# A change to a kernel

A Trainium2 kernel in raw Bass. Each change is traced through the code before it is run; then its result is given, and at the end why.

## The inputs

From the reference program:

~~~python
kernel_name = 'mk_vit_tower_d1_tok_img512_r4_0a3ec5'
~~~

The reference program's inputs, by name, type and shape:

~~~text
x: float32 [64, 3, 224, 224]
L0_tok_w: float32 [128, 768]
L0_tok_b: float32 [128]
L0_attn_Wq: float32 [512, 128]
L0_attn_Wkv: float32 [1024, 128]
L0_attn_Wo: float32 [128, 512]
L0_ffn_router_w: float32 [11, 128]
L0_ffn_W1: float32 [6, 128, 341]
L0_ffn_b1: float32 [6, 341]
L0_ffn_W2: float32 [6, 341, 128]
L0_ffn_b2: float32 [6, 128]
~~~

## The kernel

This version passes the check below. Parts that the changes do not touch are left out, as marked.

~~~python
import concourse.bass as bass
from concourse import mybir
from contextlib import ExitStack
P = 128
F32 = mybir.dt.float32
F32R = mybir.dt.float32r
U32 = mybir.dt.uint32
I32 = mybir.dt.int32
ALU = mybir.AluOpType
ACT = mybir.ActivationFunctionType
AX = mybir.AxisListType
IMAGES, CHANNELS, SIDE, PATCH = 64, 3, 224, 16
GRID = SIDE // PATCH
PLACES = GRID * GRID
D = 128
K_PATCH = CHANNELS * PATCH * PATCH
KT = K_PATCH // P
ROWS8 = P // PATCH
HEADS, DH = 8, 64
PAIRS = HEADS // 2
EXPERTS, FF, PARTS = 6, 341, 11
FT = -(-EXPERTS * FF // P)
FPAD = FT * P
FEW = EXPERTS // 2
FT_FEW = -(-FEW * FF // P)
EPS = 1e-5
MASKED = -1000000.0
TILES = PLACES * IMAGES // P
HALF_W = GRID // 2
CHUNKS = TILES // HALF_W
BODY = 2 * HALF_W
AHEAD = 3
PACK = AHEAD + 1
BEHIND = 2
START = BEHIND + 1
TURNS = (TILES - PACK - START) // BODY
HALVES = 2
SUMS = GRID - 1
IPAIRS = IMAGES // 2
PT = 2 * PLACES
HP = PLACES // 2
class Tile:
    def __init__(self, turn, k):
        self.turn, self.k = turn, k
    def plus(self, d):
        return Tile(self.turn, self.k + d)
    def count(self, per, extra):
        return self.turn * (per * BODY) + (per * self.k + extra)
    def looped(self):
        return not isinstance(self.turn, int)
    def real(self):
        return self.looped() or 0 <= self.k < TILES
def norms(n):
    first, second = n.plus(AHEAD).real(), n.plus(-1).real()
    return slice(0 if first else 1, 2 if second else 1)
def until(eng, sem, value):
    if not isinstance(value, int) or value > 0:
        eng.wait_ge(sem, value)
def steps(eng, step):
    for n in range(-PACK, START):
        step(Tile(0, n))
    with eng.Fori(0, TURNS) as turn:
        for n in range(START, START + BODY):
            step(Tile(turn, n))
    for n in range(START + TURNS * BODY, TILES + BEHIND):
        step(Tile(0, n))
class Pair:
    def __init__(self, turn, k):
        self.turn, self.k = turn, k
    def plus(self, d):
        return Pair(self.turn, self.k + d)
    def count(self, per, extra):
        return self.turn * (2 * per) + (per * self.k + extra)
    def number(self):
        return self.k if isinstance(self.turn, int) else None
    def first(self):
        return self.number() == 0
    def last(self):
        return self.number() == IPAIRS - 1
def pairs(eng, pair):
    for k in range(2):
        pair(Pair(0, k))
    with eng.Fori(0, (IPAIRS - 4) // 2) as turn:
        for k in range(2, 4):
            pair(Pair(turn, k))
    for k in range(IPAIRS - 2, IPAIRS):
        pair(Pair(0, k))
def build(nc, x, tok_w, tok_b, wq, wkv, wo, router_w, w1, b1, w2, b2, part_w, out):
    h1_dram = nc.dram_tensor("h1_dram", (IMAGES, PLACES, D), F32, kind="Internal").ap()
    ctx = ExitStack()
    with ctx:
        def sb(name, shape, dt=F32, at=ctx):
            return at.enter_context(nc.sbuf_tensor(name, shape, dt))
        def sem(name):
            return ctx.enter_context(nc.semaphore(name))
        z2T = sb("z2T", [P, IMAGES, PLACES])
        w1_raw = sb("w1_raw", [P, FPAD])
        w2_raw = sb("w2_raw", [P, FT, D])
        ident = sb("ident", [P, P])
        b1_rows = sb("b1_rows", [FT, P])
        b1_col = sb("b1_col", [P, FT])
        b2_sb = sb("b2_sb", [EXPERTS, D])
        router_sb = sb("router_sb", [PARTS, D])
        routerT = sb("routerT", [P, PARTS])
        part_sb = sb("part_sb", [PARTS, EXPERTS])
        eps = sb("eps", [P, 1])
        onehot = sb("onehot", [EXPERTS, FPAD])
# ... lines 108 to 115 left out
        wq_raw = sb("wq_raw", [P, PAIRS, D], at=one)
        wk_raw = sb("wk_raw", [P, PAIRS, D], at=one)
        wv_raw = sb("wv_raw", [P, PAIRS, D], at=one)
        wo_raw = sb("wo_raw", [P, HEADS * DH], at=one)
# ... lines 120 to 158 left out
        ew = sb("ew", [EXPERTS, IMAGES], at=two)
        ew_unit = sb("ew_unit", [P, FT, IMAGES], at=two)
        b2w = sb("b2w", [P, IMAGES], at=two)
        late_w = sb("late_w", [1, 2], at=two)
        late_used = sb("late_used", [1, 1], I32, at=two)
        ewp = sb("ewp", [P, 2, FT, 2], at=two)
# ... lines 165 to 174 left out
        bank = [ctx.enter_context(nc.psum_tensor(f"bank{i}", [P, 512], F32)) for i in range(8)]
        xT_ps = bank[0:2]
        wide = bank[2:4]
        s_ps, t_ps, y_ps, h_ps = bank[4:8]
        tw_in, bias_in, attn_w_in, mlp_w_in = sem("tw_in"), sem("bias_in"), sem("attn_w_in"), sem("mlp_w_in")
        x_in = [sem("x_in0"), sem("x_in1")]
        consts, zeroed, prep_pe, prep_ev, prep_hi = \
            sem("consts"), sem("zeroed"), sem("prep_pe"), sem("prep_ev"), sem("prep_hi")
        packed = sem("packed")
        xT_ready, xT_done = sem("xT_ready"), sem("xT_done")
        proj_ready, h0_done = sem("proj_ready"), sem("h0_done")
        stats_done = [sem("stats1_done"), sem("stats2_done")]
        moments_done, log_done, guess_done = sem("moments_done"), sem("log_done"), sem("guess_done")
        newton = sem("newton")
        z_ready, zT_ready, zT_done, zT_lo_done = \
            sem("z_ready"), sem("zT_ready"), sem("zT_done"), sem("zT_lo_done")
        kq_ready, kq_done = sem("kq_ready"), sem("kq_done")
        vw_ready, vw_done = sem("vw_ready"), sem("vw_done")
        s_ready, masked, max_done, shifted, exp_done, sum_done, inv_done, p_ready = \
            sem("s_ready"), sem("masked"), sem("max_done"), sem("shifted"), sem("exp_done"), \
            sem("sum_done"), sem("inv_done"), sem("p_ready")
        pT_ready, pT_done, pv_ready, h1_done = sem("pT_ready"), sem("pT_done"), sem("pv_ready"), sem("h1_done")
        h1_saved = [sem("h1_saved0"), sem("h1_saved1")]
        z2_ready, z2T_ready, z2T_done = sem("z2_ready"), sem("z2T_ready"), sem("z2T_done")
        route_vec, route_pe, route_act, route_pool = \
            sem("route_vec"), sem("route_pe"), sem("route_act"), sem("route_pool")
        w_hi_done, w_lo_done = sem("w_hi_done"), sem("w_lo_done")
        row_summed, second_gate = sem("row_summed"), sem("second_gate")
        zp_hi_done, zp_ready = sem("zp_hi_done"), sem("zp_ready")
        up_ready, gelu_done, gw_hi_done, gw_ready, down_done = \
            sem("up_ready"), sem("gelu_done"), sem("gw_hi_done"), sem("gw_ready"), sem("down_done")
        late_vec, late_known, ewp_ready = sem("late_vec"), sem("late_known"), sem("ewp_ready")
        yT_done, o_ready, o_done = sem("yT_done"), sem("o_ready"), sem("o_done")
        h1_loaded = [sem("h1_loaded0"), sem("h1_loaded1")]
        o_saved = [sem("o_saved0"), sem("o_saved1")]
        block = ctx.enter_context(nc.Block())
        def load_x(eng, r, half):
            for a in range(2):
                src = x[:, :, bass.ds((2 * r + a) * PATCH, PATCH), half * HALF_W * PATCH:(half + 1) * HALF_W * PATCH]
                src = src.rearrange("b c y w -> b c y w")
                for c in range(CHANNELS):
                    eng.dma_start(xbuf[a * IMAGES:(a + 1) * IMAGES, half, c * PATCH:(c + 1) * PATCH, :],
                                  src[:, c, :, :]).then_inc(x_in[half], 16)
        X_DMAS = 2 * CHANNELS * 16
        def by_use(eng, mlp):
            used = eng.value_load(late_used[0:1, 0:1], min_val=0, max_val=1)
            with eng.If(used < 1):
                mlp(FT_FEW)
            with eng.Else():
                mlp(FT)
        @block.sync
        def _(sp):
            load_x(sp, 0, 0)
            sp.wait_ge(attn_w_in, 4 * 16)
            load_x(sp, 0, 1)
            def save_h1(m):
                sp.wait_ge(h1_done, m.count(1, 1))
                r2 = m.k // GRID * 2
                w = m.k % GRID
                for a in range(2):
                    place = m.turn * (2 * GRID) + ((r2 + a) * GRID + w)
                    sp.dma_start(h1_dram[:, bass.ds(place, 1), :].rearrange("b o d -> b (o d)"),
                                 h1[a * IMAGES:(a + 1) * IMAGES, m.k % 2, :]).then_inc(h1_saved[m.k % 2], 16)
            def step(n):
                m = n.plus(AHEAD)
                if m.real() and m.k % HALF_W == HALF_W - 1 and (m.looped() or m.k + BODY < TILES):
                    sp.wait_ge(packed, m.count(2, 2))
                    load_x(sp, m.turn + (m.k // BODY + 1), m.k // HALF_W % 2)
                if n.plus(-1).real():
                    save_h1(n.plus(-1))
            steps(sp, step)
            for k in range(2):
                sp.wait_ge(h1_saved[k], 32 * TILES // 2)
            def load_h1(j):
                if j.number() not in (0, 1):
                    sp.wait_ge(o_done, j.count(1, -1))
                for b in range(2):
                    img = j.count(2, b)
                    sp.dma_start(h1_in[:, j.k % 2, 2 * b:2 * b + 2, :],
                                 h1_dram[bass.ds(img, 1), :, :].rearrange("o (p a) d -> (o p) a d", a=2)
                                 ).then_inc(h1_loaded[j.k % 2], 16)
            def save(j):
                sp.wait_ge(o_done, j.count(1, 1))
                for b in range(2):
                    img = j.count(2, b)
                    sp.dma_start(out[bass.ds(img, 1), :, :].rearrange("o (p a) d -> (o p) a d", a=2),
                                 o_sb[:, j.k % 2, 2 * b:2 * b + 2, :]).then_inc(o_saved[j.k % 2], 16)
            def pair(j):
                load_h1(j)
                if not j.first():
                    save(j.plus(-1))
                if j.last():
                    save(j)
            pairs(sp, pair)
            for k in range(2):
                sp.wait_ge(o_saved[k], 32 * IPAIRS // 2)
        @block.gpsimd
        def _(pool):
            pool.memset(ident[:, :], 0.0).then_inc(zeroed, 1)
            pool.memset(mask[:, :, :], 3.0e38).then_inc(zeroed, 1)
            pool.memset(eps[:, :], EPS).then_inc(consts, 1)
            pool.memset(b1_rows[:, :], 0.0).then_inc(zeroed, 1)
            pool.memset(w1_raw[:, EXPERTS * FF:FPAD], 0.0).then_inc(zeroed, 1)
            pool.memset(w2_raw[:, FT - 1, :], 0.0).then_inc(zeroed, 1)
            pool.wait_ge(zeroed, 5)
            pool.affine_select(out=ident[:, :], in_=ident[:, :], compare_op=ALU.not_equal, fill=1.0,
                               base=0, pattern=[[-1, P]], channel_multiplier=1).then_inc(consts, 1)
            for a in range(2):
                pool.wait_ge(consts, 2 + a)
                m = mask[a * IMAGES:(a + 1) * IMAGES, :, :]
                pool.affine_select(out=m, in_=m, compare_op=ALU.is_ge, fill=MASKED, base=0,
                                   pattern=[[0, HEADS], [-1, IMAGES]], channel_multiplier=1).then_inc(consts, 1)
            pool.wait_ge(consts, 4)
            pool.memset(onehot[:, :], 1.0).then_inc(route_pool, 1)
            pool.iota(places[:, :], pattern=[[1, PARTS]], base=0, channel_multiplier=0,
                      allow_small_or_imprecise_dtypes=True).then_inc(route_pool, 1)
            pool.wait_ge(route_pool, 2)
            pool.affine_select(out=onehot[:, :], in_=onehot[:, :], compare_op=ALU.is_ge, fill=0.0, base=0,
                               pattern=[[1, FPAD]], channel_multiplier=-FF).then_inc(route_pool, 1)
            pool.wait_ge(route_pool, 3)
            pool.affine_select(out=onehot[:, :], in_=onehot[:, :], compare_op=ALU.is_ge, fill=0.0, base=FF - 1,
                               pattern=[[-1, FPAD]], channel_multiplier=FF).then_inc(route_pool, 1)
            pool.memset(late_expert[:, :], 1.0).then_inc(route_pool, 1)
            pool.wait_ge(route_pool, 5)
            pool.affine_select(out=late_expert[:, :], in_=late_expert[:, :], compare_op=ALU.is_ge, fill=0.0,
                               base=-FEW, pattern=[[0, 1]], channel_multiplier=1).then_inc(route_pool, 1)
            def step(n):
                b = n.k % 2
                if n.real():
                    pool.wait_ge(max_done, n.count(1, 1))
                    pool.tensor_tensor(sm[:, b, :, :], sm[:, b, :, :],
                                       smax[:, b, :].unsqueeze(2).to_broadcast([P, HEADS, IMAGES]),
                                       ALU.subtract).then_inc(shifted, 1)
                if n.real():
                    pool.wait_ge(inv_done, n.count(1, 1))
                    pool.tensor_tensor(pe_[:, b, :, :], pe_[:, b, :, :],
                                       sinv[:, b, :].unsqueeze(2).to_broadcast([P, HEADS, IMAGES]),
                                       ALU.mult).then_inc(p_ready, 1)
            steps(pool, step)
# ... lines 314 to 316 left out
            pool.wait_ge(w_hi_done, 1)
            pool.tensor_tensor(w1_lo[:, :], w1_raw[:, :], w1_hi[:, :].bitcast(F32), ALU.subtract).then_inc(w_lo_done, 1)
            pool.wait_ge(w_hi_done, 2)
            pool.tensor_tensor(w2_lo[:, :, :], w2_raw[:, :, :], w2_hi[:, :, :].bitcast(F32), ALU.subtract).then_inc(w_lo_done, 1)
            def mlp(tiles):
                def weigh(j, t):
                    pool.wait_ge(gelu_done, j.count(tiles, t + 1))
                    if not (j.first() and t < 4):
                        pool.wait_ge(down_done, j.count(tiles, t - 3))
                    if t == 0:
                        pool.wait_ge(ewp_ready, j.count(1, 1))
                    pool.tensor_tensor(gw_hi[:, t % 4, :].rearrange("p (b s) -> p b s", b=2),
                                       g[:, t % 4, :].rearrange("p (b s) -> p b s", b=2),
                                       ewp[:, j.k % 2, t, :].unsqueeze(2).to_broadcast([P, 2, PLACES]),
                                       ALU.mult).then_inc(gw_hi_done, 1)
                def pair(j):
                    for t in range(tiles):
                        weigh(j, t)
                pairs(pool, pair)
            pool.wait_ge(late_known, 1)
            by_use(pool, mlp)
        @block.scalar
        def _(act):
            act.dma_start(tw_raw[:, :], tok_w).then_inc(tw_in, 16)
            act.dma_start(tok_bias[:, :], tok_b.partition_broadcast(P)).then_inc(bias_in, 16)
            for dst, src in ((wq_raw, wq), (wk_raw, wkv[0:HEADS * DH, :]), (wv_raw, wkv[HEADS * DH:2 * HEADS * DH, :])):
                act.dma_start(dst[:, :, :], src.rearrange("(t p) j -> p t j", p=P)).then_inc(attn_w_in, 16)
            act.dma_start(wo_raw[:, :], wo).then_inc(attn_w_in, 16)
            act.wait_ge(zeroed, 5)
            act.wait_ge(x_in[0], X_DMAS)
            full = (FT - 1) * P
            rest = EXPERTS * FF - full
            act.dma_start(w1_raw[:, 0:EXPERTS * FF].rearrange("p (e f) -> p e f", e=EXPERTS),
                          w1.rearrange("e d f -> d e f")).then_inc(mlp_w_in, 16)
            w2_rows = w2.rearrange("e f d -> (e f) d")
            act.dma_start(w2_raw[:, 0:FT - 1, :], w2_rows[0:full, :].rearrange("(t p) d -> p t d", p=P)).then_inc(mlp_w_in, 16)
            act.dma_start(w2_raw[0:rest, FT - 1, :], w2_rows[full:full + rest, :]).then_inc(mlp_w_in, 16)
            b1_flat = b1.rearrange("e f -> (e f)")
            act.dma_start(b1_rows[0:FT - 1, :], b1_flat[0:full].rearrange("(t p) -> t p", p=P)).then_inc(mlp_w_in, 16)
            act.dma_start(b1_rows[FT - 1:FT, 0:rest], b1_flat[full:full + rest].rearrange("(o p) -> o p", o=1)).then_inc(mlp_w_in, 16)
            act.dma_start(b2_sb[:, :], b2).then_inc(mlp_w_in, 16)
            act.dma_start(router_sb[:, :], router_w).then_inc(mlp_w_in, 16)
            act.dma_start(part_sb[:, :], part_w).then_inc(mlp_w_in, 16)
            nc.scalar.preload_act_table_set("natural_log_exp_and_others")
            for i in range(2):
                act.wait_ge(prep_pe, i + 1)
                act.activation(twT[:, 3 * i:3 * i + 3, :], bank[i][:, 0:3 * P].rearrange("p (k e) -> p k e", e=D),
                               ACT.Copy).then_inc(prep_ev, 1)
            for q in range(2):
                act.wait_ge(prep_pe, 4 + q)
                act.activation(qk_hi[:, q, :, :], bank[4 + q][:, :].rearrange("p (k e) -> p k e", e=D),
                               ACT.Copy, scale=DH ** -0.5).then_inc(prep_hi, 1)
            def guess_rstd(n):
                w = norms(n)
                act.wait_ge(moments_done, n.count(1, AHEAD + 1))
                act.activation(lnv[:, w, :], moments[:, w, 1:2], ACT.Ln, bias=eps[:, 0:1]).then_inc(log_done, 1)
                act.wait_ge(log_done, n.count(1, AHEAD + 1))
                act.activation(guess[:, w, :], lnv[:, w, :], ACT.Exp, scale=-0.5).then_inc(guess_done, 1)
            def take_x(m, h):
                act.wait_ge(xT_ready, m.count(2, h + 1))
                until(act, proj_ready, m.count(1, 0))
                act.activation(xT[:, h, :, :], xT_ps[h][:, 0:3 * P].rearrange("p (k t) -> p k t", t=P),
                               ACT.Copy).then_inc(xT_done, 1)
            def take_vw(n, a):
                act.wait_ge(vw_ready, n.count(2, a + 1))
                if a == 0:
                    until(act, pv_ready, n.count(1, -1))
                act.activation(vw[:, n.k % 2, a, :, :], wide[a][:, :].rearrange("p (t f) -> p t f", f=D),
                               ACT.Copy).then_inc(vw_done, 1)
            def take_kq(m, i):
                act.wait_ge(kq_ready, m.count(2, i + 1))
                if i == 0:
                    until(act, s_ready, m.count(1, 0))
                act.activation(kq[:, 2 * i:2 * i + 2, :, :],
                               wide[i % 2][:, :].rearrange("p (h a t) -> p h a t", a=2, t=P),
                               ACT.Copy).then_inc(kq_done, 1)
# ... lines 393 to 426 left out
            steps(act, step)
            act.wait_ge(mlp_w_in, 8 * 16)
            act.wait_ge(p_ready, TILES)
            act.wait_ge(h1_saved[0], 32 * TILES // 2)
            act.wait_ge(h1_saved[1], 32 * TILES // 2)
            act.activation(w1_hi[:, :], w1_raw[:, :], ACT.Copy).then_inc(w_hi_done, 1)
            act.activation(w2_hi[:, :, :], w2_raw[:, :, :], ACT.Copy).then_inc(w_hi_done, 1)
            act.wait_ge(route_vec, 3)
            act.activation(gate[:, 1, 0:PARTS], gate[:, 0, 0:PARTS], ACT.Exp, bias=gate[:, 2, 8:9]).then_inc(route_act, 1)
            def mlp(tiles):
                def gelu(j, t):
                    act.wait_ge(up_ready, j.count(tiles, t + 1))
                    if not (j.first() and t < 4):
                        act.wait_ge(gw_ready, j.count(tiles, t - 3))
                    act.activation(g[:, t % 4, :], bank[t % 4][:, 0:PT], ACT.Gelu,
                                   bias=b1_col[:, t:t + 1]).then_inc(gelu_done, 1)
                def split_z(j):
                    until(act, up_ready, j.count(tiles, -tiles))
                    act.activation(zp_hi[:, j.k % 2, :],
                                   z2T[:, bass.ds(j.count(2, 0), 2), :].rearrange("p b t -> p (b t)"),
                                   ACT.Copy).then_inc(zp_hi_done, 1)
                def take_y(j):
                    act.wait_ge(down_done, j.count(tiles, tiles))
                    if not j.first():
                        act.wait_ge(o_ready, j.count(1, 0))
                    for b in range(2):
                        act.activation(yT[:, j.k % 2, b * PLACES:(b + 1) * PLACES],
                                       bank[4 + j.k % 2][:, b * PLACES:(b + 1) * PLACES], ACT.Identity,
                                       bias=b2p[:, j.k % 2, b:b + 1]).then_inc(yT_done, 1)
                def pair(j):
                    for t in range(tiles):
                        gelu(j, t)
                        if t == 1 and not j.last():
                            split_z(j.plus(1))
                        if t == 3 and not j.first():
                            take_y(j.plus(-1))
                    if j.last():
                        take_y(j)
                pairs(act, pair)
            act.activation(zp_hi[:, 0, :], z2T[:, 0:2, :].rearrange("p b t -> p (b t)"), ACT.Copy).then_inc(zp_hi_done, 1)
            act.wait_ge(route_vec, 19)
            act.wait_ge(late_known, 1)
            act.wait_ge(prep_ev, 9)
            by_use(act, mlp)
        @block.tensor
        def _(pe):
            def mm3(o, a_hi, a_lo, b_hi, b_lo, start, stop):
                pe.matmul(o, a_hi, b_hi, start=start, stop=False)
                pe.matmul(o, a_lo, b_hi, start=False, stop=False)
                return pe.matmul(o, a_hi, b_lo, start=False, stop=stop)
            pe.wait_ge(consts, 4)
            pe.wait_ge(tw_in, 16)
            for i in range(2):
                for k in range(3):
                    mm = pe.transpose(bank[i][:, k * P:(k + 1) * P], tw_raw[:, (3 * i + k) * P:(3 * i + k + 1) * P], ident[:, :])
                mm.then_inc(prep_pe, 1)
            pe.wait_ge(attn_w_in, 4 * 16)
            for t in range(PAIRS):
                mm = pe.transpose(bank[2][:, t * P:(t + 1) * P], wo_raw[:, t * P:(t + 1) * P], ident[:, :])
            mm.then_inc(prep_pe, 1)
            for q in range(2):
                for t in range(PAIRS):
                    r = slice(q * DH, (q + 1) * DH)
                    mm = pe.matmul(bank[4 + q][:, t * P:(t + 1) * P], wk_raw[r, t, :], wq_raw[r, t, :], start=True, stop=True)
                mm.then_inc(prep_pe, 1)
            pe.wait_ge(prep_ev, 5)
            for q in range(2):
                for t in range(PAIRS):
                    r = slice(q * DH, (q + 1) * DH)
                    mm = pe.matmul(bank[6 + q][:, t * P:(t + 1) * P], wv_raw[r, t, :], woT[r, t, :], start=True, stop=True)
                mm.then_inc(prep_pe, 1)
            pe.wait_ge(prep_ev, 7)
            def turn_x(m, h):
                pe.wait_ge(packed, m.count(2, h + 1))
                until(pe, xT_done, m.count(2, h - 1))
                for k in range(3):
                    row = (3 * h + k) * ROWS8
                    mm = pe.transpose(xT_ps[h][:, k * P:(k + 1) * P],
                                      patch[:, m.k % 2, row:row + ROWS8, :].rearrange("p r c -> p (r c)"), ident[:, :])
                mm.then_inc(xT_ready, 1)
            def project(m, h):
                pe.wait_ge(xT_done, m.count(2, h + 1))
                if h == 0:
                    until(pe, h0_done, m.count(1, 0))
                    until(pe, z2T_done, m.count(2, -2 * 5))
                for k in range(h * KT // 2, (h + 1) * KT // 2):
                    mm = pe.matmul(h_ps[:, 0:D], xT[:, h, k % 3, :], twT[:, k, :], start=(k == 0), stop=(k == KT - 1))
                if h == 1:
                    mm.then_inc(proj_ready, 1)
            def turn_z(m):
                pe.wait_ge(z_ready, m.count(1, 1))
                until(pe, h1_done, m.count(1, -3))
                pe.transpose(y_ps[:, 0:P], z[:, m.k % 2, :], ident[:, :]).then_inc(zT_ready, 1)
            def keys(m, i):
# ... lines 521 to 527 left out
                for q in range(2):
                    mm = mm3(wide[i % 2][:, q * 2 * P:(q + 1) * 2 * P], qk_hi[:, q, i, :], qk_lo[:, q, i, :],
                             zT_hi[:, :, :].rearrange("p a t -> p (a t)"), zT_lo[:, :, :].rearrange("p a t -> p (a t)"),
                             True, True)
                mm.then_inc(kq_ready, 1)
            def values(n, a):
                if n.k % 2 == 0:
                    pe.wait_ge(kq_done, n.count(2, a + 3))
                else:
                    pe.wait_ge(vw_done, n.count(2, a - 1))
                lhs = zT[:, n.k % HALF_W, a * IMAGES:(a + 1) * IMAGES]
                for q in range(2):
                    mm = pe.matmul(wide[a][q * IMAGES:(q + 1) * IMAGES, :], lhs, vo[:, q, :, :], start=True, stop=True)
                mm.then_inc(vw_ready, 1)
            def scores(n):
                pe.wait_ge(kq_done, n.count(2, 4 - n.k % 2 * 2))
                until(pe, masked, n.count(1, 0))
                for a in range(2):
                    t = slice(a * IMAGES, (a + 1) * IMAGES)
                    mm = pe.matmul(s_ps[t, :], zT[:, n.k % HALF_W, t], kq[:, :, n.k % 2, t], start=True, stop=True)
                mm.then_inc(s_ready, 1)
            def turn_p(m):
                pe.wait_ge(p_ready, m.count(1, 1))
                until(pe, pT_done, m.count(1, 0))
                for t in range(PAIRS):
                    mm = pe.transpose(t_ps[:, t * P:(t + 1) * P], pe_[:, m.k % 2, 2 * t:2 * t + 2, :].rearrange("p h k -> p (h k)"), ident[:, :])
                mm.then_inc(pT_ready, 1)
            def mix(m, h):
                if h == 0:
# ... lines 557 to 565 left out
                if h == 1:
                    mm.then_inc(pv_ready, 1)
            def turn_z2(m):
                pe.wait_ge(z2_ready, m.count(1, 1))
                h0_seen = m.count(1, 6) if m.looped() else min(m.k + 6, TILES)
                pe.wait_ge(h0_done, h0_seen)
                pe.transpose(h_ps[:, 0:P], z2[:, m.k % 2, :], ident[:, :]).then_inc(z2T_ready, 1)
# ... lines 573 to 607 left out
            steps(pe, step)
            pe.wait_ge(mlp_w_in, 8 * 16)
            pe.wait_ge(vw_done, 2 * TILES)
            pe.transpose(bank[3][:, 0:FT], b1_rows[:, :], ident[0:FT, 0:FT])
            pe.transpose(bank[3][:, 64:64 + PARTS], router_sb[:, :], ident[0:PARTS, 0:PARTS]).then_inc(prep_pe, 1)
            pe.wait_ge(prep_ev, 9)
            pe.wait_ge(route_vec, 1)
            pe.wait_ge(z2T_done, 2 * TILES)
            pe.matmul(bank[6][0:IMAGES, 0:PARTS], zsum[:, :], routerT[:, :], start=True, stop=True).then_inc(route_pe, 1)
            pe.wait_ge(route_vec, 13)
            pe.transpose(bank[6][0:PARTS, 0:IMAGES], gate[:, 7, 0:PARTS], ident[0:IMAGES, 0:IMAGES]).then_inc(route_pe, 1)
            pe.wait_ge(route_vec, 14)
            pe.matmul(bank[6][0:EXPERTS, 0:IMAGES], part_sb[:, :], gateT[:, :], start=True, stop=True).then_inc(route_pe, 1)
            pe.wait_ge(route_vec, 16)
            pe.wait_ge(route_pool, 6)
            pe.matmul(bank[7][0:1, 0:IMAGES], late_expert[:, :], ew[:, :], start=True, stop=True).then_inc(route_pe, 1)
            for t in range(FT):
                mm = pe.matmul(bank[4 + t // 8][:, t % 8 * IMAGES:(t % 8 + 1) * IMAGES], onehot[:, t * P:(t + 1) * P],
                               ew[:, :], start=True, stop=True)
            pe.matmul(bank[6][:, 0:IMAGES], b2_sb[:, :], ew[:, :], start=True, stop=True).then_inc(route_pe, 1)
            pe.wait_ge(w_lo_done, 2)
            def mlp(tiles):
                def up(j, t):
                    if t == 0:
                        pe.wait_ge(zp_ready, j.count(1, 1))
                    if not (j.first() and t < 4):
                        pe.wait_ge(gelu_done, j.count(tiles, t - 3))
                    f = slice(t * P, (t + 1) * P)
                    mm3(bank[t % 4][:, 0:PT], w1_hi[:, f], w1_lo[:, f], zp_hi[:, j.k % 2, :], zp_lo[:, j.k % 2, :],
                        True, True).then_inc(up_ready, 1)
                def down(j, t):
                    pe.wait_ge(gw_ready, j.count(tiles, t + 1))
                    if t == 0 and j.number() not in (0, 1):
                        pe.wait_ge(yT_done, j.count(2, -2))
                    mm = mm3(bank[4 + j.k % 2][:, 0:PT], w2_hi[:, t, :], w2_lo[:, t, :], gw_hi[:, t % 4, :],
                             gw_lo[:, t % 4, :], t == 0, t == tiles - 1)
                    mm.then_inc(down_done, 1)
                    return mm
                def turn_y(j):
                    pe.wait_ge(yT_done, j.count(2, 2))
                    if not j.first():
                        pe.wait_ge(o_done, j.count(1, 0))
                    for b in range(2):
                        for a in range(2):
                            c = 2 * b + a
                            mm = pe.transpose(bank[6][0:HP, c * D:(c + 1) * D],
                                              yT[:, j.k % 2, b * PLACES + a:(b + 1) * PLACES:2], ident[:, :])
                    mm.then_inc(o_ready, 1)
                lead = 3
                for t in range(lead):
                    up(Pair(0, 0), t)
                def pair(j):
                    for t in range(tiles):
                        if t + lead < tiles:
                            up(j, t + lead)
                        elif not j.last():
                            up(j.plus(1), t + lead - tiles)
                        down(j, t)
                        if t == 5 and not j.first():
                            turn_y(j.plus(-1))
                    if j.last():
                        turn_y(j)
                pairs(pe, pair)
            pe.wait_ge(route_vec, 19)
            pe.wait_ge(late_known, 1)
            by_use(pe, mlp)
        @block.vector
        def _(dve):
            dve.wait_ge(prep_pe, 3)
            dve.tensor_copy(woT[:, :, :], bank[2][:, :].rearrange("p (t f) -> p t f", f=D)).then_inc(prep_ev, 1)
            for q in range(2):
                dve.wait_ge(prep_hi, 1 + q)
                dve.scalar_tensor_tensor(out=qk_lo[:, q, :, :], in0=bank[4 + q][:, :].rearrange("p (k e) -> p k e", e=D),
                                         scalar=DH ** -0.5, in1=qk_hi[:, q, :, :].bitcast(F32), op0=ALU.mult,
                                         op1=ALU.subtract).then_inc(prep_ev, 1)
            for q in range(2):
                dve.wait_ge(prep_pe, 6 + q)
# ... lines 685 to 687 left out
            def newton_step(n):
# ... lines 689 to 699 left out
                dve.wait_ge(newton, n.count(3, 3 * AHEAD + 3))
            def norm_apply(which, src, dst, done):
                dve.tensor_scalar(dst, src, moments[:, which, 0:1], rstd[:, which, 0:1], ALU.subtract, ALU.mult).then_inc(done, 1)
            def pack(m, h):
                c, w = m.k // HALF_W % 2, m.k % HALF_W
                rows = slice(h * CHANNELS * PATCH // 2, (h + 1) * CHANNELS * PATCH // 2)
                if h == 0:
                    if w == 0:
                        dve.wait_ge(x_in[c], m.turn * X_DMAS + X_DMAS * (m.k // BODY + 1))
                    until(dve, xT_ready, m.count(2, -2))
                dve.tensor_copy(patch[:, m.k % 2, rows, :], xbuf[:, c, rows, w * PATCH:(w + 1) * PATCH]).then_inc(packed, 1)
# ... lines 711 to 760 left out
            def sum_row(c):
                span = slice(c * GRID, PLACES if c == SUMS - 1 else (c + 1) * GRID)
                return dve.tensor_reduce(zpart[:, :, c], z2T[:, :, span], AX.X, ALU.add)
            def step_and_sum(n):
                step(n)
                c = n.k - START - TURNS * BODY
                if not n.looped() and 0 <= c < SUMS - 1:
                    dve.wait_ge(z2T_done, 2 * BODY * (c // 2 + 1))
                    sum_row(c).then_inc(row_summed, 1)
            steps(dve, step_and_sum)
            rv = [0]
            def link(ins):
                rv[0] += 1
                ins.then_inc(route_vec, 1)
            dve.wait_ge(prep_pe, 8)
            dve.tensor_copy(b1_col[:, :], bank[3][:, 0:FT]).then_inc(prep_ev, 1)
            dve.tensor_copy(routerT[:, :], bank[3][:, 64:64 + PARTS]).then_inc(prep_ev, 1)
            dve.wait_ge(z2T_done, 2 * TILES)
            dve.wait_ge(p_ready, TILES)
            dve.wait_ge(h1_saved[0], 32 * TILES // 2)
            dve.wait_ge(h1_saved[1], 32 * TILES // 2)
            sum_row(SUMS - 1).then_inc(row_summed, 1)
            dve.wait_ge(row_summed, SUMS)
            link(dve.tensor_reduce(zsum[:, :], zpart[:, :, :], AX.X, ALU.add))
            dve.wait_ge(route_pe, 1)
            link(dve.tensor_scalar(gate[:, 0, 0:PARTS], bank[6][0:IMAGES, 0:PARTS], 1.0 / PLACES, None, ALU.mult))
            dve.wait_ge(route_vec, 2)
            link(dve.tensor_reduce(gate[:, 2, 8:9], gate[:, 0, 0:PARTS], AX.X, ALU.max, negate=True))
            dve.wait_ge(route_act, 1)
            link(dve.tensor_reduce(gate[:, 2, 9:10], gate[:, 1, 0:PARTS], AX.X, ALU.add))
            dve.wait_ge(route_vec, 4)
            link(dve.reciprocal(gate[:, 2, 10:11], gate[:, 2, 9:10]))
            dve.wait_ge(route_vec, 5)
            link(dve.tensor_scalar(gate[:, 3, 0:PARTS], gate[:, 1, 0:PARTS], gate[:, 2, 10:11], None, ALU.mult))
            dve.wait_ge(route_vec, 6)
            link(dve.max(gate[:, 4, 0:8], gate[:, 3, 0:PARTS]))
            dve.wait_ge(route_vec, 7)
            link(dve.max_index(gate_idx[:, :], gate[:, 4, 0:8], gate[:, 3, 0:PARTS]))
            link(dve.tensor_tensor(gate[:, 2, 11:12], gate[:, 4, 0:1], gate[:, 4, 1:2], ALU.add))
            dve.wait_ge(route_vec, 9)
            link(dve.reciprocal(gate[:, 2, 12:13], gate[:, 2, 11:12]))
            link(dve.tensor_copy(gate[:, 2, 14:16], gate_idx[:, 0:2]))
            dve.wait_ge(route_vec, 11)
            dve.wait_ge(route_pool, 2)
            link(dve.tensor_scalar(gate[:, 5, 0:PARTS], places[:, :], gate[:, 2, 14:15], gate[:, 4, 0:1], ALU.is_equal, ALU.mult))
            dve.tensor_scalar(gate[:, 6, 0:PARTS], places[:, :], gate[:, 2, 15:16], gate[:, 4, 1:2],
                              ALU.is_equal, ALU.mult).then_inc(second_gate, 1)
            dve.wait_ge(route_vec, 12)
            dve.wait_ge(second_gate, 1)
            dve.tensor_tensor(gate[:, 7, 0:PARTS], gate[:, 5, 0:PARTS], gate[:, 6, 0:PARTS], ALU.add).then_inc(second_gate, 1)
            dve.wait_ge(second_gate, 2)
            link(dve.tensor_scalar(gate[:, 7, 0:PARTS], gate[:, 7, 0:PARTS], gate[:, 2, 12:13], None, ALU.mult))
            dve.wait_ge(route_pe, 2)
            link(dve.tensor_copy(gateT[:, :], bank[6][0:PARTS, 0:IMAGES]))
            dve.wait_ge(route_pe, 3)
            link(dve.tensor_copy(ew_raw[:, :], bank[6][0:EXPERTS, 0:IMAGES]))
            dve.wait_ge(route_vec, 15)
            link(dve.scalar_tensor_tensor(out=ew[:, :], in0=ew_raw[:, :], scalar=1e-6, in1=ew_raw[:, :],
                                          op0=ALU.is_gt, op1=ALU.mult))
            dve.wait_ge(route_pe, 4)
            dve.tensor_reduce(late_w[:, 0:1], bank[7][0:1, 0:IMAGES], AX.X, ALU.add).then_inc(late_vec, 1)
            dve.wait_ge(late_vec, 1)
            dve.tensor_scalar(late_used[:, :], late_w[:, 0:1], 0.0, None, ALU.is_gt).then_inc(late_known, 1)
            dve.wait_ge(route_pe, 5)
            for i in range(2):
                link(dve.tensor_copy(ew_unit[:, 8 * i:8 * i + 8, :],
                                     bank[4 + i][:, :].rearrange("p (t b) -> p t b", b=IMAGES)))
            link(dve.tensor_copy(b2w[:, :], bank[6][:, 0:IMAGES]))
            dve.wait_ge(route_vec, 19)
            def weights_of(j):
                img = j.count(2, 0)
                dve.tensor_copy(b2p[:, j.k % 2, :], b2w[:, bass.ds(img, 2)])
                dve.tensor_copy(ewp[:, j.k % 2, :, :], ew_unit[:, :, bass.ds(img, 2)]).then_inc(ewp_ready, 1)
            def split_z(j):
                b = j.k % 2
                src = z2T[:, bass.ds(j.count(2, 0), 2), :].rearrange("p b t -> p (b t)")
                dve.wait_ge(zp_hi_done, j.count(1, 1))
                dve.tensor_tensor(zp_lo[:, b, :], src, zp_hi[:, b, :].bitcast(F32), ALU.subtract).then_inc(zp_ready, 1)
            def add_h1(j):
                dve.wait_ge(o_ready, j.count(1, 1))
                k = j.k // 2
                dve.wait_ge(h1_loaded[j.k % 2], j.turn * 32 + 32 * (k + 1))
                until(dve, o_saved[j.k % 2], j.turn * 32 + 32 * k)
                dve.tensor_tensor(o_sb[:, j.k % 2, :, :], bank[6][0:HP, :].rearrange("p (c d) -> p c d", d=D),
                                  h1_in[:, j.k % 2, :, :], ALU.add).then_inc(o_done, 1)
            def mlp(tiles):
                def weigh(j, t):
                    dve.wait_ge(gw_hi_done, j.count(tiles, t + 1))
                    if not (j.first() and t < 4):
                        dve.wait_ge(down_done, j.count(tiles, t - 3))
                    if t == 0:
                        dve.wait_ge(ewp_ready, j.count(1, 1))
                    for b in range(2):
                        s = slice(b * PLACES, (b + 1) * PLACES)
                        lo = dve.scalar_tensor_tensor(out=gw_lo[:, t % 4, s], in0=g[:, t % 4, s],
                                                      scalar=ewp[:, j.k % 2, t, b:b + 1],
                                                      in1=gw_hi[:, t % 4, s].bitcast(F32), op0=ALU.mult,
                                                      op1=ALU.subtract)
                    lo.then_inc(gw_ready, 1)
                def pair(j):
                    for t in range(tiles):
                        weigh(j, t)
                        if t == 2 and not j.last():
                            split_z(j.plus(1))
                        if t == 4 and not j.last():
                            weights_of(j.plus(1))
                        if t == 6 and not j.first():
                            add_h1(j.plus(-1))
                    if j.last():
                        add_h1(j)
                pairs(dve, pair)
            split_z(Pair(0, 0))
            weights_of(Pair(0, 0))
            by_use(dve, mlp)
_INS = ['x', 'L0_tok_w', 'L0_tok_b', 'L0_attn_Wq', 'L0_attn_Wkv', 'L0_attn_Wo', 'L0_ffn_router_w', 'L0_ffn_W1',
        'L0_ffn_b1', 'L0_ffn_W2', 'L0_ffn_b2']
_PARTITIONS = [(6,), (5, 1), (4, 2), (4, 1, 1), (3, 3), (3, 2, 1), (3, 1, 1, 1), (2, 2, 2), (2, 2, 1, 1),
               (2, 1, 1, 1, 1), (1, 1, 1, 1, 1, 1)]
def kernel(**inputs):
    import numpy as _np
    import concourse.bacc as _bacc
    from concourse import mybir as _mybir
    from concourse.bass_utils import run_bass_kernel_spmd as _run
    nc = _bacc.Bacc("TRN2", target_bir_lowering=False, num_devices=1)
    arrays, args = {}, []
    for name in _INS:
        a = _np.ascontiguousarray(inputs[name])
        arrays[f"in_{name}"] = a
        args.append(nc.dram_tensor(f"in_{name}", a.shape, _mybir.dt.from_np(a.dtype), kind="ExternalInput").ap())
    table = _np.zeros((PARTS, EXPERTS), dtype=_np.float32)
    for i, parts in enumerate(_PARTITIONS):
        for e, n in enumerate(parts):
            table[i, e] = n / 6
    arrays["in_part_w"] = table
    args.append(nc.dram_tensor("in_part_w", table.shape, F32, kind="ExternalInput").ap())
    out = nc.dram_tensor("out_0", (IMAGES, PLACES, D), F32, kind="ExternalOutput").ap()
# ... lines 897 to 900 left out
~~~

## The check

Each version is built for the chip and then run in the instruction-level simulator with its race detector on. The run must end, and the outputs must be finite and agree with the reference within bounds. A version can fail by a data race, a semaphore race, a deadlock, NaN or inf, wrong values, a read of memory that it has not written, or a refusal by the build. The simulator fills memory that was never written with NaN and refuses most reads of bytes that still belong to an earlier tile.

## Change 1, to the kernel above

~~~diff
--- before.py
+++ after.py
@@ -199,7 +199,7 @@
         route_vec, route_pe, route_act, route_pool = \
             sem("route_vec"), sem("route_pe"), sem("route_act"), sem("route_pool")
         w_hi_done, w_lo_done = sem("w_hi_done"), sem("w_lo_done")
-        row_summed, second_gate = sem("row_summed"), sem("second_gate")
+        row_summed, second_gate, unit_weights_done = sem("row_summed"), sem("second_gate"), sem("unit_weights_done")
         zp_hi_done, zp_ready = sem("zp_hi_done"), sem("zp_ready")
         up_ready, gelu_done, gw_hi_done, gw_ready, down_done = \
             sem("up_ready"), sem("gelu_done"), sem("gw_hi_done"), sem("gw_ready"), sem("down_done")
@@ -217,6 +217,7 @@
                                   src[:, c, :, :]).then_inc(x_in[half], 16)
         X_DMAS = 2 * CHANNELS * 16
         def by_use(eng, mlp):
+            eng.wait_ge(late_known, 1)
             used = eng.value_load(late_used[0:1, 0:1], min_val=0, max_val=1)
             with eng.If(used < 1):
                 mlp(FT_FEW)
@@ -224,9 +225,25 @@
                 mlp(FT)
         @block.sync
         def _(sp):
+            for dst, src in ((wq_raw, wq), (wk_raw, wkv[0:HEADS * DH, :]), (wv_raw, wkv[HEADS * DH:2 * HEADS * DH, :])):
+                sp.dma_start(dst[:, :, :], src.rearrange("(t p) j -> p t j", p=P)).then_inc(attn_w_in, 16)
+            sp.dma_start(wo_raw[:, :], wo).then_inc(attn_w_in, 16)
             load_x(sp, 0, 0)
-            sp.wait_ge(attn_w_in, 4 * 16)
             load_x(sp, 0, 1)
+            sp.wait_ge(zeroed, 5)
+            full = (FT - 1) * P
+            rest = EXPERTS * FF - full
+            sp.dma_start(w1_raw[:, 0:EXPERTS * FF].rearrange("p (e f) -> p e f", e=EXPERTS),
+                          w1.rearrange("e d f -> d e f")).then_inc(mlp_w_in, 16)
+            w2_rows = w2.rearrange("e f d -> (e f) d")
+            sp.dma_start(w2_raw[:, 0:FT - 1, :], w2_rows[0:full, :].rearrange("(t p) d -> p t d", p=P)).then_inc(mlp_w_in, 16)
+            sp.dma_start(w2_raw[0:rest, FT - 1, :], w2_rows[full:full + rest, :]).then_inc(mlp_w_in, 16)
+            b1_flat = b1.rearrange("e f -> (e f)")
+            sp.dma_start(b1_rows[0:FT - 1, :], b1_flat[0:full].rearrange("(t p) -> t p", p=P)).then_inc(mlp_w_in, 16)
+            sp.dma_start(b1_rows[FT - 1:FT, 0:rest], b1_flat[full:full + rest].rearrange("(o p) -> o p", o=1)).then_inc(mlp_w_in, 16)
+            sp.dma_start(b2_sb[:, :], b2).then_inc(mlp_w_in, 16)
+            sp.dma_start(router_sb[:, :], router_w).then_inc(mlp_w_in, 16)
+            sp.dma_start(part_sb[:, :], part_w).then_inc(mlp_w_in, 16)
             def save_h1(m):
                 sp.wait_ge(h1_done, m.count(1, 1))
                 r2 = m.k // GRID * 2
@@ -333,30 +350,11 @@
                     for t in range(tiles):
                         weigh(j, t)
                 pairs(pool, pair)
-            pool.wait_ge(late_known, 1)
             by_use(pool, mlp)
         @block.scalar
         def _(act):
             act.dma_start(tw_raw[:, :], tok_w).then_inc(tw_in, 16)
             act.dma_start(tok_bias[:, :], tok_b.partition_broadcast(P)).then_inc(bias_in, 16)
-            for dst, src in ((wq_raw, wq), (wk_raw, wkv[0:HEADS * DH, :]), (wv_raw, wkv[HEADS * DH:2 * HEADS * DH, :])):
-                act.dma_start(dst[:, :, :], src.rearrange("(t p) j -> p t j", p=P)).then_inc(attn_w_in, 16)
-            act.dma_start(wo_raw[:, :], wo).then_inc(attn_w_in, 16)
-            act.wait_ge(zeroed, 5)
-            act.wait_ge(x_in[0], X_DMAS)
-            full = (FT - 1) * P
-            rest = EXPERTS * FF - full
-            act.dma_start(w1_raw[:, 0:EXPERTS * FF].rearrange("p (e f) -> p e f", e=EXPERTS),
-                          w1.rearrange("e d f -> d e f")).then_inc(mlp_w_in, 16)
-            w2_rows = w2.rearrange("e f d -> (e f) d")
-            act.dma_start(w2_raw[:, 0:FT - 1, :], w2_rows[0:full, :].rearrange("(t p) d -> p t d", p=P)).then_inc(mlp_w_in, 16)
-            act.dma_start(w2_raw[0:rest, FT - 1, :], w2_rows[full:full + rest, :]).then_inc(mlp_w_in, 16)
-            b1_flat = b1.rearrange("e f -> (e f)")
-            act.dma_start(b1_rows[0:FT - 1, :], b1_flat[0:full].rearrange("(t p) -> t p", p=P)).then_inc(mlp_w_in, 16)
-            act.dma_start(b1_rows[FT - 1:FT, 0:rest], b1_flat[full:full + rest].rearrange("(o p) -> o p", o=1)).then_inc(mlp_w_in, 16)
-            act.dma_start(b2_sb[:, :], b2).then_inc(mlp_w_in, 16)
-            act.dma_start(router_sb[:, :], router_w).then_inc(mlp_w_in, 16)
-            act.dma_start(part_sb[:, :], part_w).then_inc(mlp_w_in, 16)
             nc.scalar.preload_act_table_set("natural_log_exp_and_others")
             for i in range(2):
                 act.wait_ge(prep_pe, i + 1)
@@ -464,8 +462,6 @@
                         take_y(j)
                 pairs(act, pair)
             act.activation(zp_hi[:, 0, :], z2T[:, 0:2, :].rearrange("p b t -> p (b t)"), ACT.Copy).then_inc(zp_hi_done, 1)
-            act.wait_ge(route_vec, 19)
-            act.wait_ge(late_known, 1)
             act.wait_ge(prep_ev, 9)
             by_use(act, mlp)
         @block.tensor
@@ -621,11 +617,6 @@
             pe.wait_ge(route_vec, 16)
             pe.wait_ge(route_pool, 6)
             pe.matmul(bank[7][0:1, 0:IMAGES], late_expert[:, :], ew[:, :], start=True, stop=True).then_inc(route_pe, 1)
-            for t in range(FT):
-                mm = pe.matmul(bank[4 + t // 8][:, t % 8 * IMAGES:(t % 8 + 1) * IMAGES], onehot[:, t * P:(t + 1) * P],
-                               ew[:, :], start=True, stop=True)
-            pe.matmul(bank[6][:, 0:IMAGES], b2_sb[:, :], ew[:, :], start=True, stop=True).then_inc(route_pe, 1)
-            pe.wait_ge(w_lo_done, 2)
             def mlp(tiles):
                 def up(j, t):
                     if t == 0:
@@ -656,6 +647,11 @@
                 lead = 3
                 for t in range(lead):
                     up(Pair(0, 0), t)
+                for t in range(tiles):
+                    mm = pe.matmul(bank[4 + t // 8][:, t % 8 * IMAGES:(t % 8 + 1) * IMAGES],
+                                   onehot[:, t * P:(t + 1) * P], ew[:, :], start=True, stop=True)
+                pe.matmul(bank[6][:, 0:IMAGES], b2_sb[:, :], ew[:, :], start=True, stop=True).then_inc(route_pe, 1)
+                pe.wait_ge(w_lo_done, 2)
                 def pair(j):
                     for t in range(tiles):
                         if t + lead < tiles:
@@ -668,8 +664,7 @@
                     if j.last():
                         turn_y(j)
                 pairs(pe, pair)
-            pe.wait_ge(route_vec, 19)
-            pe.wait_ge(late_known, 1)
+            pe.wait_ge(w_lo_done, 1)
             by_use(pe, mlp)
         @block.vector
         def _(dve):
@@ -821,16 +816,10 @@
             dve.tensor_reduce(late_w[:, 0:1], bank[7][0:1, 0:IMAGES], AX.X, ALU.add).then_inc(late_vec, 1)
             dve.wait_ge(late_vec, 1)
             dve.tensor_scalar(late_used[:, :], late_w[:, 0:1], 0.0, None, ALU.is_gt).then_inc(late_known, 1)
-            dve.wait_ge(route_pe, 5)
-            for i in range(2):
-                link(dve.tensor_copy(ew_unit[:, 8 * i:8 * i + 8, :],
-                                     bank[4 + i][:, :].rearrange("p (t b) -> p t b", b=IMAGES)))
-            link(dve.tensor_copy(b2w[:, :], bank[6][:, 0:IMAGES]))
-            dve.wait_ge(route_vec, 19)
-            def weights_of(j):
+            def weights_of(j, tiles):
                 img = j.count(2, 0)
                 dve.tensor_copy(b2p[:, j.k % 2, :], b2w[:, bass.ds(img, 2)])
-                dve.tensor_copy(ewp[:, j.k % 2, :, :], ew_unit[:, :, bass.ds(img, 2)]).then_inc(ewp_ready, 1)
+                dve.tensor_copy(ewp[:, j.k % 2, 0:tiles, :], ew_unit[:, 0:tiles, bass.ds(img, 2)]).then_inc(ewp_ready, 1)
             def split_z(j):
                 b = j.k % 2
                 src = z2T[:, bass.ds(j.count(2, 0), 2), :].rearrange("p b t -> p (b t)")
@@ -863,14 +852,21 @@
                         if t == 2 and not j.last():
                             split_z(j.plus(1))
                         if t == 4 and not j.last():
-                            weights_of(j.plus(1))
+                            weights_of(j.plus(1), tiles)
                         if t == 6 and not j.first():
                             add_h1(j.plus(-1))
                     if j.last():
                         add_h1(j)
+                split_z(Pair(0, 0))
+                dve.wait_ge(route_pe, 5)
+                dve.tensor_copy(b2w[:, :], bank[6][:, 0:IMAGES])
+                for i in range(tiles // 8):
+                    ws = dve.tensor_copy(ew_unit[:, 8 * i:8 * i + 8, :],
+                                         bank[4 + i][:, :].rearrange("p (t b) -> p t b", b=IMAGES))
+                ws.then_inc(unit_weights_done, 1)
+                dve.wait_ge(unit_weights_done, 1)
+                weights_of(Pair(0, 0), tiles)
                 pairs(dve, pair)
-            split_z(Pair(0, 0))
-            weights_of(Pair(0, 0))
             by_use(dve, mlp)
 _INS = ['x', 'L0_tok_w', 'L0_tok_b', 'L0_attn_Wq', 'L0_attn_Wkv', 'L0_attn_Wo', 'L0_ffn_router_w', 'L0_ffn_W1',
         'L0_ffn_b1', 'L0_ffn_W2', 'L0_ffn_b2']
~~~

### Trace

1. Hunks in diff order.
- New semaphore `unit_weights_done`.
- `by_use` now begins with `eng.wait_ge(late_known, 1)`.
- sync: takes over the attention weight loads (`attn_w_in`) and, after `zeroed` 5, the eight MLP loads (`mlp_w_in`); its wait on `attn_w_in` goes.
- gpsimd: its own `late_known` wait goes.
- scalar: loses the loads, the `zeroed` and `x_in[0]` waits, and later `route_vec` 19 and `late_known`.
- tensor: the `onehot` matmuls (banks 4, 5), the `b2_sb` matmul (bank 6) and the `w_lo_done` 2 wait move into `mlp`, after three `up` calls; `w_lo_done` 1 precedes `by_use`.
- vector: the `ew_unit` and `b2w` copies, `split_z(Pair(0, 0))` and the first `weights_of` move into `mlp`; `weights_of` takes `tiles`.

2. Constants: `EXPERTS * FF` = 2046, so `FT` = 16 and `FPAD` = 2048. `FEW * FF` = 1023, so `FT_FEW` = 8. `tiles` is 8 or 16, and `tiles // 8` is 1 or 2 exactly, so `ws` always exists.

3. Do the sync loads race the memsets? `w1_raw[:, 2046:2048]`, `w2_raw[:, 15, :]` and `b1_rows` are zeroed by gpsimd with `zeroed`. All five increments must land before `sp.wait_ge(zeroed, 5)` passes, and the eight loads follow it. Those memsets wait on nothing, so sync cannot stick there. `attn_w_in` reaches 64 and `mlp_w_in` 128 as before, and the printed consumers ask for the full totals. That matches the Trainium skill's DMA page, where only the full count means landed data. No printed wait uses a partial sum of these shared semaphores.

4. Was the dropped `sp.wait_ge(attn_w_in, 4 * 16)` protecting memory? It only showed that weights had landed, not that anything had read them, so it could not have guarded a reuse. `load_x(sp, 0, 1)` writes the other half of `xbuf` and counts on `x_in[1]`. The wait was pacing.

5. What did the scalar engine's removed `zeroed` 5 wait carry? It reads `eps` in `guess_rstd`, and `w1_raw` and `w2_raw` for the high parts. For `eps`: tensor waits `consts` 4, which takes the `eps` memset, `ident` and both mask halves; scalar then waits `prep_pe` 1. For the zeroed tails: scalar waits `mlp_w_in` 128, and those increments come from loads issued after sync saw `zeroed` 5. Both chains are complete. `b1_rows` reaches the tensor engine by the same `mlp_w_in` path.

6. Does each engine see `late_used` before `value_load`? The vector engine writes it with `.then_inc(late_known, 1)`, and all four callers now pass the wait inside `by_use`. The vector engine itself is included, so its same-engine read is covered. Nothing writes `late_used` again.

7. Do dangling `route_vec` waits remain? Three links were removed, leaving 16. The last link is the one for `ew`, and the highest printed wait is tensor's `route_vec` 16. All 19-waits are gone. `route_pe` still gets increment 4 from the `late_expert` matmul and 5 from `b2_sb`; the latter sits in each branch, of which one runs.

8. Early `up(Pair(0, 0), t)`, t = 0..2, reads `w1_hi`, `w1_lo`, `zp_hi` and `zp_lo`. Is `w_lo_done` 1 enough? Gpsimd computes `w1_lo` after `w_hi_done` 1 and increments first; the `w2_lo` instruction stands behind a wait for `w_hi_done` 2. The Trainium skill's GPSIMD page warns that a core may begin the next Pool instruction before others finish, but completion needs all eight cores; each core works through its queue in order, so the `w2_lo` instruction cannot complete before `w1_lo`. Value 1 therefore proves `w1_lo`, and transitively `w1_hi`. `zp_ready` 1 proves `zp_lo`, whose producer waited `zp_hi_done` 1.

9. Are banks 0 to 2 free at that point? Tensor passed `xT_done` for the last tiles in `project`, and `vw_done` 2*TILES for the wide banks. Bank 3, reached at t = 3, was read under `prep_ev` 9. No reader is left.

10. Is there a cycle? The vector engine sets `late_known` needing only `route_pe` 4, which tensor issues outside `by_use`. Vector then runs `split_z`, needing `zp_hi_done` 1, issued by scalar before its `by_use`. Tensor gets `zp_ready` 1, runs three ups, then `onehot` and `b2_sb`, giving `route_pe` 5. Vector copies, and `ewp_ready` becomes 1. Gpsimd has `gelu_done` 1 from scalar after `up_ready` 1 and needs no `down_done` for t < 4. `gw_hi_done`, then `gw_ready`, then `down(0, 0)`. `w_lo_done` 2 comes from gpsimd before its `by_use`. The chain terminates.

11. Banks 4 to 6. `onehot` matmuls fill t*64 columns: t = 0..7 is bank 4, 0 to 511; t = 8..15 is bank 5. Earlier contents are finished: tensor has seen `late_known`, which follows the vector engine's attention work, and bank 6's last read, `ew_raw`, precedes `route_vec` 16. Each start clears bits, but no group accumulates over another, so the data stays.

12. Can `down` overwrite bank 4 while vector copies it? `down(0, 0)` waits `gw_ready` 1. That needs vector's `weigh`, behind `unit_weights_done` 1. `down` of pair 1 in bank 5 is later still. `turn_y(0)` writes bank 6 after `yT_done` 2, which needs all of pair 0's downs, so `b2w` is already copied. During the copies tensor can be in `up(0, 3)` on bank 3 and scalar reads banks 0 to 3: different banks.

13. `b2w` and, with 16 tiles, the first `ew_unit` half carry no increment of their own. Does `unit_weights_done` 1 cover them? The Trainium skill's TensorE and PSUM pages call VectorE strict FIFO, and the increment is on the last copy, so it fires after the earlier copies on that engine. The VectorE page's stale-read warning is met by this wait. The same FIFO covers `b2p` before `ewp_ready`; scalar reads `b2p` only after `down_done`, which depends on that chain.

14. With 8 tiles, `ew_unit[:, 8:16, :]` is never written. `weights_of` reads `0:tiles`, and both `weigh` functions read t < tiles, for pair 0, the looped pairs and pair 31 alike. Unwritten bytes stay unread. `b2w` needs no split: it covers all experts in one matmul.

15. Do later trips change? Pair 1: `weights_of(j.plus(1), tiles)` at t = 4 of pair 0 makes `ewp_ready` 2. `weigh` of a middle pair still asks `j.count(1, 1)`. Pair 31 issues no further `weights_of`, giving 32 in total. The first call supplies 1 inside the branch that runs, as before it did outside.

16. Scalar without `route_vec` 19: it never reads `ew_unit`; `b1_col` is covered by `prep_ev` 9, and writes to `g` follow `late_known`. The left-out attention lines and gpsimd lines 314 to 316 are not judged.

17. No fault found. The riskiest new access is tensor's early `up` reading `w1_lo` beside gpsimd's `w2_lo` work, closed by `pe.wait_ge(w_lo_done, 1)`; next is `weights_of` reading `b2w`, closed by `dve.wait_ge(unit_weights_done, 1)`. The forecast is a pass.

Verdict before the run: it passes the check (chance of passing: 90 in 100).

### Result

The version passed the check.

## Why change 1 passed

A near version read memory that it had not written, or went out of bounds:

~~~text
RuntimeError: Attempt to read data for sbuf tensor ew_unit (id: 67) accessed memory that's potentially conflicting with
  - xbuf (line 93, 
~~~

From that version to this one:

~~~diff
--- before.py
+++ after.py
@@ -817,8 +817,8 @@
             dve.wait_ge(late_vec, 1)
             dve.tensor_scalar(late_used[:, :], late_w[:, 0:1], 0.0, None, ALU.is_gt).then_inc(late_known, 1)
-            def weights_of(j):
+            def weights_of(j, tiles):
                 img = j.count(2, 0)
                 dve.tensor_copy(b2p[:, j.k % 2, :], b2w[:, bass.ds(img, 2)])
-                dve.tensor_copy(ewp[:, j.k % 2, :, :], ew_unit[:, :, bass.ds(img, 2)]).then_inc(ewp_ready, 1)
+                dve.tensor_copy(ewp[:, j.k % 2, 0:tiles, :], ew_unit[:, 0:tiles, bass.ds(img, 2)]).then_inc(ewp_ready, 1)
             def split_z(j):
                 b = j.k % 2
@@ -853,5 +853,5 @@
                             split_z(j.plus(1))
                         if t == 4 and not j.last():
-                            weights_of(j.plus(1))
+                            weights_of(j.plus(1), tiles)
                         if t == 6 and not j.first():
                             add_h1(j.plus(-1))
@@ -866,5 +866,5 @@
                 ws.then_inc(unit_weights_done, 1)
                 dve.wait_ge(unit_weights_done, 1)
-                weights_of(Pair(0, 0))
+                weights_of(Pair(0, 0), tiles)
                 pairs(dve, pair)
             by_use(dve, mlp)
~~~

The riskiest point is the branch with `tiles` = 8. The copies into `ew_unit` now run `for i in range(tiles // 8)`, so only `ew_unit[:, 0:8, :]` is written, while the tensor holds 16 groups. The old code copied both halves before the branch, which made the full read `ew_unit[:, :, bass.ds(img, 2)]` safe. Here the read is cut to `ew_unit[:, 0:tiles, bass.ds(img, 2)]`. Both `weigh` functions index `ewp` only with t below `tiles`, so groups 8 to 15 are neither written nor read.

The near version kept the full read. Its message names `ew_unit` and a potential conflict with `xbuf`, a tensor allocated earlier: the unwritten half still belonged to `xbuf`. The 8-tile branch must have been the one taken: with `tiles` = 16 both halves are written, and the cut slices equal the full ones, so the two versions would not differ.

The deciding rule is the stated check, which refuses a read of bytes that still belong to an earlier tile, together with the message. The extra groups would have reached only unused `ewp` entries.

Order is kept too. `dve.wait_ge(unit_weights_done, 1)` stands between the copies and `weights_of`, `pe.wait_ge(w_lo_done, 1)` precedes the early `up` calls, and `late_known` is waited on inside `by_use`. The simulator pass settles nothing about a chip.

The trace in hindsight. The forecast was right. Step 14 decided it: writes cover 8 groups, reads stop at `tiles`, and all pairs agree. It did not say that the unwritten bytes belonged to `xbuf`, which the message supplies.

The counts hold on recount: 16 `link` calls remain, `ewp_ready` reaches 1 + 31 = 32, `FT_FEW` is 8.

Step 5 followed only the removed `zeroed` wait. It left `act.wait_ge(x_in[0], X_DMAS)` unclosed; no moved load touches `xbuf`, so that wait was pacing. Steps 9 and 11 lean partly on left-out attention lines for earlier bank readers. On the 8-tile branch, the one taken, the pass settles in the simulator the doubts about the moved loads, the early `up` calls and banks 4 to 6.

To carry over. When a fill is moved into a branch that writes only part of a buffer, check every later read, whole-buffer copies included, against the smaller written extent, above all where the buffer reuses the bytes of an earlier tensor.
